# A change to a kernel

A Trainium2 kernel in raw Bass. Each change is traced through the code before it is run; then its result is given, and at the end why.

## The inputs

From the reference program:

~~~python
kernel_name = 'mk_flamingo_gated_d1_seqx_r8_996d9e'
~~~

The reference program's inputs, by name, type and shape:

~~~text
x: float32 [64, 128, 128]
ctx_768: float32 [64, 120, 96]
g_xattn: float32 [1]
g_ffn: float32 [1]
L0_xattn_Wq: float32 [128, 128]
L0_xattn_bq: float32 [128]
L0_xattn_Wk: float32 [96, 128]
L0_xattn_bk: float32 [128]
L0_xattn_Wv: float32 [96, 128]
L0_xattn_bv: float32 [128]
L0_xattn_Wo: float32 [128, 128]
L0_xattn_bo: float32 [128]
L0_ffn_n1_w: float32 [128]
L0_ffn_n2_w: float32 [128]
L0_ffn_wq: float32 [128, 128]
L0_ffn_wk: float32 [128, 128]
L0_ffn_wv: float32 [128, 128]
L0_ffn_wo: float32 [128, 128]
L0_ffn_qn_w: float32 [8]
L0_ffn_kn_w: float32 [8]
L0_ffn_gate_w: float32 [4, 128]
L0_ffn_e0_up: float32 [256, 128]
L0_ffn_e0_down: float32 [128, 256]
L0_ffn_e1_w1: float32 [256, 128]
L0_ffn_e1_w2: float32 [256, 128]
L0_ffn_e1_down: float32 [128, 256]
L0_ffn_e2_l1: float32 [256, 128]
L0_ffn_e2_l2: float32 [256, 256]
L0_ffn_e2_l3: float32 [256, 256]
L0_ffn_e2_l4: float32 [128, 256]
L0_ffn_e3_down: float32 [128, 128]
L0_ffn_e3_up: float32 [256, 128]
L0_ffn_e3_out: float32 [128, 256]
~~~

## The kernel

This version passes the check below. Parts that the changes do not touch are left out, as marked.

~~~python
from contextlib import ExitStack
import numpy as np
import concourse.bass as bass
from concourse import mybir
F32 = mybir.dt.float32
BF16 = mybir.dt.bfloat16
F32R = mybir.dt.float32r
ALU = mybir.AluOpType
ACT = mybir.ActivationFunctionType
AX = mybir.AxisListType
P = 128
SEQS = 64
KV = 120
DC = 96
H = 16
HD = 8
E = 4
HID = 256
KEEP = 32
UP = P - KEEP
G = 4
NG = SEQS // G
TOK = G * P
CT = G * KV
HT = 4
NT = H // HT
VW = HD + 1
PACK = 2
VS = PACK * VW
PAIRS = G // 2
SLOTS = 8
SPLIT = 3
HIGH_LOW = {"q": (0, 1, 0), "k": (0, 0, 1)}
LN_EPS = 1e-5
RMS_EPS = 1.1920929e-07
SCALE = float(HD) ** -0.5
MASKED = -1e30
F32_MAX = float(np.finfo(np.float32).max)
WCOLS = [("Wq", P), ("Wk", P), ("Wv", P), ("Wo", P), ("wqk", 2 * P), ("wv", P), ("wo", UP), ("gate", P),
# ... lines 40 to 42 left out
VCOLS = ["bv", "bq", "bk", "n1", "n2", "qn", "kn", "gx", "gf"]
ROWS = ["bo"]
HID_AT = {"e1": 0, "e2_l1": 2, "e0_up": 4, "e3_down": 6, "e2_l2": 0, "e2_l3": 2, "e3_up": 4}
DOWN_OF = {0: "e0_up", 1: "e1", 2: "e2_l3", 3: "e3_up"}
DOWNS = [1, 0, 2, 3]
OP = {"N": "A", "A": "A", "B": "B", "D": "B"}
RINGS = {"w": ["w0", "w1", "w2", "w3"], "s2": ["s2a", "s2b"], "pv": ["pv"], "t": ["t"]}
BANKS = ["w0", "w1", "w2", "w3", "s2a", "s2b", "pv", "t"]
def exact(part, b, first):
    return [(part, "s2", (b, c), "s2") for c in range(first, first + 2)]
def estimate(part, b):
    return [(part, "s1", (b, c), "w") for c in range(NT)]
def values(part, b):
    return [(part, "pv", (b, c), "pv" if b % 2 and c == NT - 1 else None) for c in range(NT)]
def one(part, work, index=0, ring="w"):
    return [(part, work, index, ring)]
def fill(part, name, c):
    return [(part, "fill", (name, c), "w")]
def self_attention():
    return (exact("D", 0, 0) + fill("M", "down", 1) + exact("D", 0, 2)
            + one("B", "qk", 0) + one("B", "qk", 1) + one("B", "qk", 2) + one("B", "qk", 3)
            + exact("D", 1, 0) + estimate("A", 0) + exact("D", 1, 2)
            + one("B", "squares", 0, None) + values("D", 0)
            + exact("D", 2, 0) + estimate("A", 1) + exact("D", 2, 2)
            + values("D", 1) + fill("M", "down", 0) + one("B", "sums", 0, None)
            + exact("D", 3, 0) + one("D", "oT", 0, "t") + estimate("A", 2) + exact("D", 3, 2)
            + values("D", 2) + one("D", "nT", 0, "t") + one("B", "root", 0, None))
def second_experts():
    return (fill("M", "e2_l2", 0) + one("D", "wo", 0, "t") + one("B", "scale", 0, None) + values("D", 3) + estimate("A", 3)
            + fill("M", "e2_l2", 1) + one("D", "oT", 1, "t") + fill("M", "e3_up", 0) + fill("M", "e3_up", 1)
            + one("D", "nT", 1, "t") + one("A", "mT") + fill("M", "e2_l3", 0) + one("D", "wo", 1, "t")
            + one("D", "out", 0, None) + one("D", "squares", 0, None) + one("B", "qT") + one("B", "kT")
            + fill("M", "e2_l3", 1))
def cross_attention():
    return (exact("A", 0, 0) + fill("M", "down", 2) + exact("A", 0, 2) + one("B", "v")
            + exact("A", 1, 0) + estimate("B", 0) + exact("A", 1, 2)
            + one("D", "norm", 0, None) + one("B", "init", 0, None) + one("B", "copy", 0, None) + one("A", "base", 0, None)
            + one("N", "load", 0, None) + values("A", 0)
            + exact("A", 2, 0) + estimate("B", 1) + exact("A", 2, 2)
            + values("A", 1) + fill("M", "down", 3) + one("M", "store", 0, None) + one("D", "xfT")
            + exact("A", 3, 0) + one("A", "oT", 0, "t") + estimate("B", 2) + exact("A", 3, 2)
            + one("N", "stats", 0, None) + one("N", "norm", 0, None)
            + values("A", 2) + one("D", "logits") + one("A", "nT", 0, "t"))
def first_experts():
    return (fill("D", "e1_w1", 0) + one("A", "wo", 0, "t") + values("A", 3) + fill("D", "e1_w2", 0)
            + one("D", "gates", 0, None) + one("A", "oT", 1, "t") + estimate("B", 3) + one("A", "nT", 1, "t")
            + fill("D", "e1_w1", 1) + one("A", "wo", 1, "t") + one("A", "stats", 0, None) + fill("D", "e1_w2", 1)
            + one("N", "xT") + one("D", "gates", 1, None) + one("B", "mT") + fill("D", "e2_l1", 0)
            + one("N", "q") + fill("D", "e2_l1", 1) + one("A", "norm", 0, None) + one("N", "k")
            + fill("D", "e3_down", 0) + one("D", "gates", 2, None) + fill("D", "e0_up", 0)
            + one("A", "hT") + fill("D", "e0_up", 1) + one("N", "v") + one("D", "gates", 3, None) + one("D", "gates", 4, None))
def slot_of(part, b, c):
    return (("AD".index(part) * G + b) * NT + c) % SLOTS
SCHEDULE = self_attention() + second_experts() + cross_attention() + first_experts()
def bank_of_each_use():
    at, out = dict.fromkeys(RINGS, 0), {}
    for part, work, index, ring in SCHEDULE:
        if ring:
            out[part, work, index] = RINGS[ring][at[ring] % len(RINGS[ring])]
            at[ring] += 1
    return out
BANK = bank_of_each_use()
def uses_before(parts, key=None):
    n = dict.fromkeys(BANKS, 0)
    for part, work, index, ring in SCHEDULE:
        if (part, work, index) == key:
            break
        if ring and part in parts:
            n[BANK[part, work, index]] += 1
    return n
PARTS = "NABDM"
RAMP = [(-1, "N"), (0, "NA"), (1, "NAB"), (2, "NABD")]
LOOP = (3, NG - 1)
TAIL = [(NG - 1, "ABDM"), (NG, "BDM"), (NG + 1, "DM"), (NG + 2, "M")]
class Step:
# ... lines 118 to 120 left out
        self.before = {k: uses_before(parts, k)[BANK[k]] for k in self.works if k in BANK}
        full = uses_before(PARTS)
        self.base = dict.fromkeys(BANKS, 0)
# ... lines 124 to 134 left out
    def group(self, part):
        return self.t + 1 - PARTS.index(part)
    def first(self, part):
        return self.parts != PARTS and self.group(part) == 0
    def fills(self, *key):
        return self.base[BANK[key]] + self.before[key] + 1
    def drains(self, sources, fill=None):
        uses = {}
        for key in sources:
            uses[BANK[key]] = max(uses.get(BANK[key], 0), self.before[key] + 1)
        if fill is not None:
            uses[BANK[fill]] = max(uses.get(BANK[fill], 0), self.before[fill])
        pairs = [(bank, self.base[bank] + n) for bank, n in uses.items()]
        return [(bank, n) for bank, n in pairs if not isinstance(n, int) or n > 0]
    def settled(self):
        pairs = [(bank, self.base[bank]) for bank in RINGS["w"]]
        return [(bank, n) for bank, n in pairs if not isinstance(n, int) or n > 0]
def merged(sources, free):
    waits = dict(sources)
    for bank, n in free:
        waits[bank] = n
    return list(waits.items())
def run_steps(engine, step):
    for t, parts in RAMP:
        step(Step(t, parts))
    with engine.Fori(*LOOP) as t:
        step(Step(t, PARTS))
    for t, parts in TAIL:
        step(Step(t, parts))
def build(nc, x, ctxT, weights, vcols, rows, out):
    ctx = ExitStack()
    with ctx:
        def sb(name, shape, dt=F32):
            return ctx.enter_context(nc.sbuf_tensor(name, shape, dt))
        def sem(name):
            return ctx.enter_context(nc.semaphore(name))
        psum = {b: ctx.enter_context(nc.psum_tensor(f"ps_{b}", [P, 512], F32)) for b in BANKS}
        filled = {b: sem(f"filled_{b}") for b in BANKS}
        drained = {b: sem(f"drained_{b}") for b in BANKS}
        W = sb("W", [P, sum(n for _, n in WCOLS)])
# ... lines 175 to 181 left out
        gx, gf = tg[:, 0:1], tg[:, 1:2]
        qns = sb("qns", [P, 1])
        gxbo = sb("gxbo", [P, P])
# ... lines 185 to 187 left out
        rms_eps = sb("rms_eps", [P, G])
        one = sb("one", [P, 1])
        tick = sb("tick", [P, 1])
        lower = sb("lower", [P, E * E])
        above = sb("above", [P, 1, P], BF16)
        of_head, pick = sb("of_head", [P, NT, HT]), sb("pick", [P, HT])
        xt, xn, x1, xc, x2, yb, ym, hb = (sb(n, [P, G, P]) for n in ("xt", "xn", "x1", "xc", "x2", "yb", "ym", "hb"))
        ctT = sb("ctT", [DC, CT])
        xnT, xfT = (sb(n, [P, TOK]) for n in ("xnT", "xfT"))
        hT = sb("hT", [P, TOK])
        keys = {"A": KV, "B": P}
        xf = sb("xf", [P, G, P])
        split = {o: sb("split_" + o, [P, 2, TOK], F32R) for o in "qk"}
        scratch = {p + o: nc.dram_tensor(f"scratch_{p}{o}", [P * SPLIT, TOK], F32, kind="Internal").ap() for p in "AB" for o in "qk"}
        qTb = {p: sb("qTb" + p, [P, TOK], BF16) for p in "AB"}
        kTb = {p: sb("kTb" + p, [P, G * keys[p]], BF16) for p in "AB"}
        qd = {p: sb("qd" + p, [P, HT, NT, TOK], F32R) for p in "AB"}
        kst = {p: sb("kst" + p, [P, NT, G * keys[p]], F32R) for p in "AB"}
        kd = {p: sb("kd" + p, [P, HT, G * keys[p]], BF16) for p in "AB"}
        VB = {p: sb("V" + p, [P, G * H * VS + VW]) for p in "AB"}
        V = {p: VB[p][:, VW:VW + G * H * VS].rearrange("p (n e) -> p n e", e=VS) for p in "AB"}
        mpad = {p: sb("mpad" + p, [P, P]) for p in "AB"}
        mneg = {p: mpad[p][:, 0:G * H].rearrange("p (j c b) -> p j c b", j=HT, c=NT) for p in "AB"}
        mTr = {p: sb("mT" + p, [G * H, P], F32R) for p in "AB"}
        qk = sb("qk", [P, G, 2 * P])
        rden = sb("rden", [P, 2 * H])
        on = sb("on", [P, 2 * P])
        onT = sb("onT", [P, 2 * P])
        oT = sb("oT", [P, TOK])
# ... lines 217 to 232 left out
        gates = sb("gates", [P, G, E])
        const_loaded, weights_loaded = sem("const_loaded"), sem("weights_loaded")
        a_cleared, b_cleared = sem("a_cleared"), sem("b_cleared")
        setup_pe, bias_ready = sem("setup_pe"), sem("bias_ready")
        setup_dve, setup_pool, setup_act = sem("setup_dve"), sem("setup_pool"), sem("setup_act")
        setup_pool_chain = sem("setup_pool_chain")
        x_loaded, ctx_loaded, stored = sem("x_loaded"), sem("ctx_loaded"), sem("stored")
        kd_ready = {p: sem("kd_ready" + p) for p in "AB"}
# ... lines 241 to 246 left out
        x1_copied, b_stats, b_pow, b_rs, hb_ready = (sem(n) for n in ("x1_copied", "b_stats", "b_pow", "b_rs", "hb_ready"))
        x2_ready, sq_ready, hs_ready, root_ready, hr_ready, qk_ready = (sem(n) for n in ("x2_ready", "sq_ready", "hs_ready", "root_ready", "hr_ready", "qk_ready"))
# ... lines 249 to 253 left out
        GROUP_STACKS, GROUP_M, USE_STORED = 16 * 2 * HT, 16 * HT, 16 * SPLIT
        def uses_of_split(st, part):
            g = st.group(part)
            if part == "N":
                return 0 if st.first("N") else 2 * g - 1
            return min(2 * g + 2, 2 * NG - 1) if isinstance(g, int) else 2 * g + 2
        SETUP_DVE, SETUP_POOL, SETUP_ACT = 1, 1, 1
        GATE_STEPS = 16
        CONSTANTS = 32
        block = ctx.enter_context(nc.Block())
        @block.sync
        def _(sp):
            sp.dma_start(vc[:], vcols).then_inc(const_loaded, 16)
            sp.dma_start(bo, rows).then_inc(const_loaded, 16)
            def store_split(st, part, to, o):
                key = (part, {"N": o, "B": o + "T"}[part], 0)
                sp.wait_ge(drained[BANK[key]], st.fills(*key))
                width = G * keys[to] if o == "k" else TOK
                rows3 = scratch[to + o].rearrange("(p s) t -> p s t", s=SPLIT)
                for s in range(SPLIT):
                    sp.dma_start(rows3[:, s, 0:width], split[o][:, HIGH_LOW[o][s], 0:width].bitcast(F32)).then_inc(split_stored[o], 16)
            def load_stacks(st, part, to):
                n = uses_of_split(st, part)
                sp.wait_ge(split_stored["q"], n * USE_STORED + USE_STORED)
                sp.wait_ge(split_stored["k"], n * USE_STORED + USE_STORED)
                rows = HD * SPLIT
                for j in range(HT):
                    at = slice(32 * j, 32 * j + rows)
                    q, k = (scratch[to + o].rearrange("(c j r) t -> j r c t", j=HT, r=rows)[j] for o in "qk")
                    sp.dma_start(qd[to][at, j, :, :].bitcast(F32), q).then_inc(stacks_loaded[to], 16)
                    sp.dma_start(kst[to][at, :, :].bitcast(F32), k[:, :, 0:G * keys[to]]).then_inc(stacks_loaded[to], 16)
            def step(st):
                for part, work, index in st.works:
                    g = st.group(part)
                    if (part, work) == ("N", "load"):
                        if not st.first("N"):
                            sp.wait_ge(xn_ready, g)
                            sp.wait_ge(x1_base, g)
                        sp.dma_start(xt[:], x[bass.ds(g * G, G), :, :].rearrange("b t d -> t b d")).then_inc(x_loaded, 16)
                        sp.dma_start(ctT[:], ctxT[:, bass.ds(g * CT, CT)]).then_inc(ctx_loaded, 16)
                    elif (part, work) == ("N", "k"):
                        if st.parts == "N":
                            sp.wait_ge(setup_dve, SETUP_DVE)
                        store_split(st, "N", "A", "q")
                        store_split(st, "N", "A", "k")
                        if st.parts == "N":
                            sp.wait_ge(a_cleared, 1)
                        else:
                            sp.wait_ge(filled[BANK["A", "s2", (G - 1, NT - 1)]], st.fills("A", "s2", (G - 1, NT - 1)))
                        load_stacks(st, "N", "A")
                    elif (part, work) == ("B", "kT"):
                        store_split(st, "B", "B", "q")
                        store_split(st, "B", "B", "k")
                        if st.first("B"):
                            sp.wait_ge(b_cleared, 1)
                        else:
                            sp.wait_ge(filled[BANK["D", "s2", (G - 1, NT - 1)]], st.fills("D", "s2", (G - 1, NT - 1)))
                        load_stacks(st, "B", "B")
                    elif (part, work) == ("M", "store"):
                        sp.wait_ge(drained[BANK["M", "fill", ("down", DOWNS[-1])]], st.fills("M", "fill", ("down", DOWNS[-1])))
                        sp.dma_start(out[bass.ds(g * G, G), :, :].rearrange("b t d -> t b d"), ym[:]).then_inc(stored, 16)
                    elif work == "mT":
                        sp.wait_ge(drained[BANK[part, "mT", 0]], st.fills(part, "mT", 0))
                        for j in range(HT):
                            row = 32 * j + HD * SPLIT
                            sp.dma_start(qd[part][row:row + 1, j, :, :].rearrange("p c (b q) -> p (c b) q", b=G).bitcast(F32),
                                         mTr[part][j * NT * G:(j + 1) * NT * G, :].bitcast(F32)).then_inc(m_loaded[part], 16)
            run_steps(sp, step)
            sp.wait_ge(stored, NG * 16)
        @block.gpsimd
        def _(pool):
            chain = [0]
            def link(ins):
                chain[0] += 1
                ins.then_inc(setup_pool_chain, 1)
                pool.wait_ge(setup_pool_chain, chain[0])
# ... lines 330 to 359 left out
            def step(st):
                for part, work, index in st.works:
                    g = st.group(part)
                    if (part, work) == ("N", "norm"):
                        pool.wait_ge(a_stats, g * 3 + 3)
                        pool.tensor_tensor(rsA[:], veA[:], neg_half[:], ALU.pow).then_inc(a_rstd, 1)
                    elif (part, work) == ("D", "squares"):
                        pool.wait_ge(y_ready, g + 1)
                        pool.tensor_tensor(sqM[:], x2[:], x2[:], ALU.mult).then_inc(m_sq, 1)
                    elif (part, work) == ("D", "norm"):
                        pool.wait_ge(m_ms, g * 2 + 2)
                        pool.tensor_tensor(rM[:], msM[:], neg_half[:], ALU.pow).then_inc(m_r, 1)
                    elif (part, work) == ("B", "copy"):
                        pool.wait_ge(b_stats, g * 3 + 3)
                        if not st.first("B"):
                            pool.wait_ge(y_ready, g)
                        pool.tensor_tensor(xc[:], x1[:], ones, ALU.mult).then_inc(x1_copied, 1)
                    elif (part, work) == ("A", "stats"):
                        pool.wait_ge(b_stats, g * 3 + 3)
                        pool.tensor_tensor(rB[:, 0], veB[:], neg_half[:], ALU.pow).then_inc(b_pow, 1)
                        pool.wait_ge(b_pow, g * 5 + 1)
                        pool.tensor_tensor(rB[:, 1], rB[:, 0], rB[:, 0], ALU.mult).then_inc(b_pow, 1)
                        pool.wait_ge(b_pow, g * 5 + 2)
                        pool.tensor_tensor(rB[:, 2], rB[:, 1], mvB[:, :, 1], ALU.mult).then_inc(b_pow, 1)
                        pool.wait_ge(b_pow, g * 5 + 3)
                        pool.tensor_tensor(rB[:, 3], rB[:, 2], rms_eps[:], ALU.add).then_inc(b_pow, 1)
                        pool.wait_ge(b_pow, g * 5 + 4)
                        pool.tensor_tensor(rB[:, 4], rB[:, 3], neg_half[:], ALU.pow).then_inc(b_pow, 1)
                        pool.wait_ge(b_pow, g * 5 + 5)
                        pool.tensor_tensor(rB[:, 5], rB[:, 4], rB[:, 0], ALU.mult).then_inc(b_rs, 1)
                    elif (part, work) == ("A", "base"):
                        if not st.first("A"):
                            pool.wait_ge(x2_ready, g)
                            pool.wait_ge(x1_copied, g)
                        else:
                            pool.wait_ge(kd_ready["A"], 1)
                            pool.memset(qd["B"][:].bitcast(F32), 0.0)
                            pool.memset(kst["B"][:].bitcast(F32), 1.0).then_inc(b_cleared, 1)
                            pool.wait_ge(bias_ready, 2)
                        pool.wait_ge(x_loaded, g * 16 + 16)
                        pool.tensor_tensor(x1[:], xt[:], gxbo[:].rearrange("p (a d) -> p a d", a=1).to_broadcast([P, G, P]),
                                           ALU.add).then_inc(x1_base, 1)
                    elif (part, work) == ("D", "s2") and index[1] % 2:
                        b, c = index
                        slot = slot_of(part, b, c - 1)
                        tile = probs[:, slot:slot + 2, :].rearrange("p s (h q) -> p (s h) q", h=HT)
                        for bank, n in st.drains([("D", "s2", (b, c - 1)), ("D", "s2", index)]):
# ... lines 407 to 413 left out
                    elif (part, work) == ("B", "squares"):
                        for bank, n in st.drains([("B", "qk", b) for b in range(G)]):
                            pool.wait_ge(drained[bank], n)
                        pool.tensor_tensor(sq[:], qk[:], qk[:], ALU.mult).then_inc(sq_ready, 1)
            run_steps(pool, step)
        @block.scalar
        def _(act):
# ... lines 421 to 424 left out
            def queries_or_keys(st, part, to, o, **affine):
                key = (part, {"N": o, "B": o + "T"}[part], 0)
                width = G * keys[to] if o == "k" else TOK
                bank = psum[BANK[key]][:, 0:width]
                act.wait_ge(filled[BANK[key]], st.fills(*key))
                nc.scalar.activation((qTb if o == "q" else kTb)[to][:], bank, ACT.Identity, **affine).then_inc(cast_ready[to], 1)
                n = uses_of_split(st, part)
                if not isinstance(n, int) or n > 0:
                    act.wait_ge(split_stored[o], n * USE_STORED)
                nc.scalar.activation(split[o][:, 0, 0:width], bank, ACT.Identity, **affine).then_inc(high_ready[o], 1)
            def step(st):
                for part, work, index in st.works:
# ... lines 437 to 439 left out
                    if (part, work) == ("N", "xT"):
                        act.wait_ge(full, st.fills(*key))
                        nc.scalar.activation(xnT[:], bank[:], ACT.Copy).then_inc(done, 1)
                    elif (part, work) == ("N", "q"):
# ... lines 444 to 451 left out
                    elif (part, work) == ("D", "xfT"):
                        act.wait_ge(full, st.fills(*key))
                        nc.scalar.activation(xfT[:], bank[:], ACT.Identity, scale=col["n2"]).then_inc(done, 1)
                    elif (part, work) == ("N", "v"):
                        act.wait_ge(full, st.fills(*key))
                        nc.scalar.activation(V["A"][0:KV, :, 0:HD],
                                             bank[0:KV, :].rearrange("p (n d) -> p n d", d=HD), ACT.Copy).then_inc(done, 1)
                    elif (part, work) == ("A", "hT"):
                        act.wait_ge(full, st.fills(*key))
                        nc.scalar.activation(hT[:], bank[:], ACT.Identity, scale=col["n1"]).then_inc(done, 1)
                    elif (part, work) == ("B", "qk"):
                        act.wait_ge(full, st.fills(*key))
                        nc.scalar.activation(qk[:, index, :], bank[:, 0:2 * P], ACT.Copy).then_inc(done, 1)
                    elif (part, work) == ("B", "v"):
                        act.wait_ge(full, st.fills(*key))
                        nc.scalar.activation(V["B"][:, :, 0:HD],
                                             bank[:].rearrange("p (n d) -> p n d", d=HD), ACT.Copy).then_inc(done, 1)
# ... lines 469 to 506 left out
        def _(dve):
            def statistics(src, stats_of, mv, ve, stats, g):
                for b in range(G):
                    ins = nc.vector.bn_stats(stats_of[:, b, :], src[:, b, :])
                ins.then_inc(stats, 1)
                dve.wait_ge(stats, g * 3 + 1)
                nc.vector.memset(sm[:, 4, 3:4], 0.0)
                for b in range(G):
                    ins = nc.vector.bn_aggr(mv[:, b, :], stats_of[:, b, :])
                ins.then_inc(stats, 1)
                dve.wait_ge(stats, g * 3 + 2)
                nc.vector.tensor_scalar(ve[:], mv[:, :, 1], LN_EPS, None, ALU.add).then_inc(stats, 1)
            def low_part(st, part, to, o, affine, scalar):
                key = (part, {"N": o, "B": o + "T"}[part], 0)
                width = G * keys[to] if o == "k" else TOK
                dve.wait_ge(high_ready[o], uses_of_split(st, part) + 1)
                nc.vector.scalar_tensor_tensor(out=split[o][:, 1, 0:width], in0=psum[BANK[key]][:, 0:width], scalar=scalar,
                                               in1=split[o][:, 0, 0:width].bitcast(F32), op0=affine, op1=ALU.subtract)\
                    .then_inc(drained[BANK[key]], 1)
            def block_diagonal_keys(part, to, g):
                dve.wait_ge(cast_ready[to], g * 2 + 2)
                for j in range(HT):
                    ins = nc.vector.tensor_scalar(kd[to][:, j, :], kTb[to][:], pick[:, j:j + 1], None, ALU.mult)
                ins.then_inc(kd_ready[to], 1)
            def step(st):
                for part, work, index in st.works:
# ... lines 533 to 567 left out
                    elif (part, work) == ("D", "squares"):
                        dve.wait_ge(m_sq, g + 1)
                        nc.vector.tensor_reduce(ssM[:], sqM[:], AX.X, ALU.add).then_inc(m_ms, 1)
                        dve.wait_ge(m_ms, g * 2 + 1)
                        nc.vector.tensor_scalar(msM[:], ssM[:], 1.0 / P, RMS_EPS, ALU.mult, ALU.add).then_inc(m_ms, 1)
                    elif (part, work) in (("N", "q"), ("N", "k")):
                        low_part(st, "N", "A", work, ALU.add, col["b" + work])
# ... lines 575 to 580 left out
                    elif (part, work) == ("B", "sums"):
# ... lines 582 to 584 left out
                        dve.wait_ge(hs_ready, g * 2 + 1)
                        nc.vector.tensor_scalar(hs[:], hs[:], 1.0 / HD, RMS_EPS, ALU.mult, ALU.add).then_inc(hs_ready, 1)
                    elif (part, work) == ("B", "scale"):
                        dve.wait_ge(root_ready, g + 1)
# ... lines 589 to 594 left out
                    elif (part, work) == ("D", "logits"):
                        logits = bank[:].rearrange("p (b e) -> p b e", b=G)[:, :, 0:E]
                        dve.wait_ge(full, st.fills(*key))
                        nc.vector.tensor_scalar(lg[:, 0], logits, 0.0, F32_MAX, ALU.max, ALU.min)
                        nc.vector.tensor_scalar(lg[:, 1], logits, 0.0, -F32_MAX, ALU.min, ALU.max).then_inc(done, 1)
                    elif (part, work) == ("D", "gates"):
                        choose_experts(st, g, index)
                    elif work == "s1":
                        b, c = index
                        k = keys[OP[part]]
                        dve.wait_ge(full, st.fills(*key))
                        nc.vector.tensor_reduce(mneg[OP[part]][:, :, c, b],
                                                bank[:, 0:HT * k].rearrange("p (h k) -> p h k", h=HT),
                                                AX.X, ALU.max, negate=True).then_inc(done, 1)
                    elif work == "fill" and index[0] == "e1_w2":
# ... lines 610 to 615 left out
                        nc.vector.scalar_tensor_tensor(out=tu, in0=th, scalar=1.0, in1=psum[u][:],
                                                       op0=ALU.add, op1=ALU.mult).then_inc(drained[u], 1)
                        dve.wait_ge(drained[u], st.fills("D", "fill", ("e1_w1", c)))
                        dve.wait_ge(full, st.fills(*key))
                        nc.vector.scalar_tensor_tensor(out=hid[:, HID_AT["e1"] + c, :], in0=tu, scalar=0.5, in1=bank[:],
                                                       op0=ALU.mult, op1=ALU.mult).then_inc(done, 1)
                    elif work == "fill" and index[0] == "down":
                        e = index[1]
# ... lines 624 to 630 left out
                        else:
                            for b, v in st.drains([("M", "fill", ("down", DOWNS[n - 1]))]):
                                dve.wait_ge(drained[b], v)
                        dve.wait_ge(full, st.fills(*key))
                        for b in range(G):
                            ins = nc.vector.scalar_tensor_tensor(
# ... lines 637 to 639 left out
                    elif work == "oT":
                        dve.wait_ge(full, st.fills(*key))
                        v = bank[:].rearrange("p (n w) -> p n w", w=32)[:, :, 0:VS].rearrange("p n (i e) -> p n i e", e=VW)
                        r = rden[:].rearrange("p (n i a) -> p n i a", i=PACK, a=1)
                        nc.vector.reciprocal(r, v[:, :, :, HD:VW]).then_inc(rden_ready[OP[part]], 1)
                        dve.wait_ge(rden_ready[OP[part]], g * PAIRS + index + 1)
                        nc.vector.tensor_tensor(on[:].rearrange("p (n i d) -> p n i d", i=PACK, d=HD), v[:, :, :, 0:HD],
                                                r.to_broadcast([P, 2 * H // PACK, PACK, HD]), ALU.mult).then_inc(done, 1)
                    elif work == "wo" and part == "A":
                        if index == 0:
                            dve.wait_ge(x1_base, g + 1)
                        dve.wait_ge(full, st.fills(*key))
                        two = slice(2 * index, 2 * index + 2)
                        nc.vector.scalar_tensor_tensor(out=x1[:, two, :], in0=bank[:, 0:2 * P].rearrange("p (s d) -> p s d", s=2),
                                                       scalar=gx, in1=x1[:, two, :], op0=ALU.mult, op1=ALU.add).then_inc(done, 1)
                    elif work == "wo":
                        dve.wait_ge(full, st.fills(*key))
                        two = slice(2 * index, 2 * index + 2)
                        nc.vector.tensor_tensor(x2[:, two, KEEP:P], bank[:, 0:2 * UP].rearrange("p (s d) -> p s d", s=2),
                                                x2[:, two, KEEP:P], ALU.add).then_inc(done, 1)
                    elif (part, work) == ("D", "out"):
                        for b, n in st.drains([("D", "wo", u) for u in range(PAIRS)]):
                            dve.wait_ge(drained[b], n)
                        dve.wait_ge(x1_copied, g + 1)
                        nc.vector.scalar_tensor_tensor(out=yb[:], in0=x2[:], scalar=gf, in1=xc[:],
                                                       op0=ALU.mult, op1=ALU.add).then_inc(y_ready, 1)
            def choose_experts(st, g, piece):
                n = [(0, 3, 6, 8, 12)[piece]]
                def link(ins):
                    ins.then_inc(gate_step, 1)
                    n[0] += 1
                    dve.wait_ge(gate_step, g * GATE_STEPS + n[0])
                def over_experts(a):
                    return a.rearrange("p (b a) -> p b a", a=1).to_broadcast([P, G, E])
                if piece == 0:
                    spot = BANK["D", "logits", 0]
                    dve.wait_ge(drained[spot], st.fills("D", "logits", 0))
                    link(nc.vector.tensor_tensor(lg[:, 4], lg[:, 0], lg[:, 1], ALU.add))
                    link(nc.vector.tensor_reduce(sm[:, 0], lg[:, 4], AX.X, ALU.max, negate=True))
# ... lines 679 to 711 left out
            dve.wait_ge(setup_act, SETUP_ACT)
            nc.vector.tensor_scalar(qns[:], col["qn"], SCALE, None, ALU.mult).then_inc(setup_dve, 1)
            dve.wait_ge(setup_dve, 1)
            nc.vector.memset(qd["A"][:].bitcast(F32), 0.0)
# ... lines 716 to 718 left out
        def _(pe):
# ... lines 720 to 722 left out
            pe.wait_ge(weights_loaded, 16)
            mm(psum["t"][:, 0:P], col["bv"].to_broadcast([P, P]), w["Wo"], start=True, stop=True).then_inc(setup_pe, 1)
            def transposes(st, key, of, n, sources=()):
                for b, v in st.drains(sources, key):
                    pe.wait_ge(drained[b], v)
                for b in range(n):
                    ins = nc.tensor.transpose(psum[BANK[key]][:, b * P:(b + 1) * P], of(b), identf[:])
                ins.then_inc(filled[BANK[key]], 1)
            def step(st):
                for part, work, index in st.works:
# ... lines 733 to 737 left out
                        transposes(st, key, lambda b: xn[:, b, :], G)
                    elif (part, work) == ("N", "q"):
                        for b, v in st.drains([("N", "xT", 0)], key):
                            pe.wait_ge(drained[b], v)
                        mm(bank[:], w["Wq"], xnT[:], start=True, stop=True).then_inc(done, 1)
                    elif (part, work) == ("N", "k"):
                        pe.wait_ge(ctx_loaded, g * 16 + 16)
                        for b, v in st.drains([], key):
                            pe.wait_ge(drained[b], v)
                        mm(bank[:, 0:CT], w["Wk"][0:DC, :], ctT[:], start=True, stop=True).then_inc(done, 1)
                    elif (part, work) == ("N", "v"):
                        for b, v in st.drains([], key):
                            pe.wait_ge(drained[b], v)
                        for b in range(G):
                            ins = mm(bank[0:KV, b * P:(b + 1) * P], ctT[:, b * KV:(b + 1) * KV], w["Wv"][0:DC, :],
                                     start=True, stop=True)
                        ins.then_inc(done, 1)
                    elif (part, work) == ("D", "xfT"):
# ... lines 756 to 761 left out
                            ins = mm(bank[:, b * P:b * P + E], xfT[:, b * P:(b + 1) * P], w["gate"][:, 0:E], start=True, stop=True)
                        ins.then_inc(done, 1)
                    elif (part, work) == ("A", "hT"):
                        pe.wait_ge(hb_ready, g + 1)
                        transposes(st, key, lambda b: hb[:, b, :], G)
                    elif (part, work) == ("B", "qk"):
                        for b, v in merged(st.settled() if index == 0 else [], st.drains([], key)):
                            pe.wait_ge(drained[b], v)
                        mm(bank[:, 0:2 * P], hT[:, index * P:(index + 1) * P], w["wqk"], start=True, stop=True).then_inc(done, 1)
                    elif (part, work) == ("B", "v"):
                        for b, v in st.drains([], key):
                            pe.wait_ge(drained[b], v)
                        for b in range(G):
# ... lines 775 to 780 left out
                    elif work == "s1" and index[1] == NT - 1:
                        b, p = index[0], OP[part]
                        k = keys[p]
                        if b == 0:
                            pe.wait_ge(cast_ready[p], g * 2 + 2)
                            pe.wait_ge(kd_ready[p], g + 1)
                        tiles = [(part, "s1", (b, c)) for c in range(NT)]
                        tile = [psum[BANK[t]][:, 0:HT * k].rearrange("p (h k) -> p h k", h=HT) for t in tiles]
                        for c in range(NT):
                            for bk, v in st.drains([], tiles[c]):
                                pe.wait_ge(drained[bk], v)
                            if p == "B":
                                mm(tile[c], identb[:], above[:].to_broadcast([P, HT, P]), start=True, stop=False)
                        for c in range(NT):
                            rows = slice(c * 32, c * 32 + 32)
                            mm(tile[c], qTb[p][rows, b * P:(b + 1) * P], kd[p][rows, :, b * k:(b + 1) * k],
                               start=p == "A", stop=True).then_inc(filled[BANK[tiles[c]]], 1)
                    elif work == "mT":
                        for b, v in st.drains([(part, "s1", (G - 1, NT - 1)), (part, "s1", (G - 1, NT - 2))], key):
                            pe.wait_ge(drained[b], v)
                        nc.tensor.transpose(bank[:, 0:P], mpad[OP[part]][:], identf[:]).then_inc(done, 1)
                    elif work == "s2":
# ... lines 803 to 808 left out
                        for bk, v in st.drains([], key):
                            pe.wait_ge(drained[bk], v)
                        o = bank[0:k, :].rearrange("p (h q) -> p h q", h=HT)
                        mm(o, kst[p][:, c, b * k:(b + 1) * k], qd[p][:, :, c, b * P:(b + 1) * P],
                           start=True, stop=True).then_inc(done, 1)
                    elif work == "pv":
                        b, c = index
                        p = OP[part]
                        k = keys[p]
                        last = (part, "pv", (b | 1, NT - 1))
                        sources = [(part, "s2", index)] if part == "A" else []
                        if part == "D":
                            pe.wait_ge(masked, g * (G * NT // 2) + (b * NT + c) // 2 + 1)
                        if index == (0, 0):
                            for bk, v in st.settled():
                                pe.wait_ge(drained[bk], v)
                        for bk, v in st.drains(sources, last if b % 2 == 0 and c == 0 else None):
                            pe.wait_ge(drained[bk], v)
                        r, i = divmod(c, PACK)
                        at = (b % 2) * 2 * P + r * P
                        for j in range(HT):
# ... lines 830 to 843 left out
                            ins = mm(bank[:, s * n:(s + 1) * n], onT[:, s * P:(s + 1) * P], w["Wo"] if part == "A" else w["wo"],
                                     start=True, stop=True)
                        ins.then_inc(done, 1)
                    elif work == "fill" and index[0] == "down":
                        h = DOWN_OF[index[1]]
                        if index[1] in (0, 1):
                            sources = st.settled()
                        else:
                            sources = st.drains([("M", "fill", (h, k)) for k in range(2)])
                        for b, v in merged(sources, st.drains([], key)):
                            pe.wait_ge(drained[b], v)
                        for b in range(G):
                            for k in range(2):
# ... lines 857 to 870 left out
                    elif work == "fill":
                        name, c = index
                        for b, v in st.drains([("D", "xfT", 0)], key):
                            pe.wait_ge(drained[b], v)
                        mm(bank[:], w[name][:, c * P:(c + 1) * P], xfT[:], start=True, stop=True).then_inc(done, 1)
            run_steps(pe, step)
def kernel(**inputs):
# ... lines 878 to 883 left out
    def wide(m):
        out = _np.zeros((P, m.shape[1]), m.dtype)
        out[:m.shape[0]] = m
        return out
    def chunks(m):
        return _np.concatenate([m[:P], m[P:]], axis=1)
    def packed(m):
        return m.reshape((H // (PACK * HT), PACK, HT, HD) + m.shape[1:]).swapaxes(1, 2).reshape(m.shape)
# ... lines 892 to 898 left out
    cols = {"bv": packed(a["bv"]), "bq": a["bq"], "bk": a["bk"], "n1": f["n1_w"], "n2": f["n2_w"], "qn": _np.tile(f["qn_w"], H),
            "kn": _np.tile(f["kn_w"], H), "gx": _np.repeat(i["g_xattn"], P), "gf": _np.repeat(i["g_ffn"], P)}
# ... lines 901 to 908 left out
    args = [nc.dram_tensor(f"in_{n}", v.shape, mybir.dt.from_np(v.dtype), kind="ExternalInput").ap() for n, v in arrays.items()]
    o = nc.dram_tensor("out_x", (SEQS, P, P), F32, kind="ExternalOutput").ap()
# ... lines 911 to 914 left out
~~~

## The check

Each version is built for the chip and then run in the instruction-level simulator with its race detector on. The run must end, and the outputs must be finite and agree with the reference within bounds. A version can fail by a data race, a semaphore race, a deadlock, NaN or inf, wrong values, a read of memory that it has not written, or a refusal by the build. The simulator fills memory that was never written with NaN and refuses most reads of bytes that still belong to an earlier tile.

## Change 1, to the kernel above

~~~diff
--- before.py
+++ after.py
@@ -46,7 +46,7 @@
 DOWN_OF = {0: "e0_up", 1: "e1", 2: "e2_l3", 3: "e3_up"}
 DOWNS = [1, 0, 2, 3]
 OP = {"N": "A", "A": "A", "B": "B", "D": "B"}
-RINGS = {"w": ["w0", "w1", "w2", "w3"], "s2": ["s2a", "s2b"], "pv": ["pv"], "t": ["t"]}
+RINGS = {"w": ["w0", "w1", "w2", "w3"], "s2": ["s2a", "s2b"], "f": ["s2a", "s2b"], "pv": ["pv"], "t": ["t"]}
 BANKS = ["w0", "w1", "w2", "w3", "s2a", "s2b", "pv", "t"]
 def exact(part, b, first):
     return [(part, "s2", (b, c), "s2") for c in range(first, first + 2)]
@@ -56,41 +56,41 @@
     return [(part, "pv", (b, c), "pv" if b % 2 and c == NT - 1 else None) for c in range(NT)]
 def one(part, work, index=0, ring="w"):
     return [(part, work, index, ring)]
-def fill(part, name, c):
-    return [(part, "fill", (name, c), "w")]
+def fill(part, name, c, ring="f"):
+    return [(part, "fill", (name, c), ring)]
+def down(e):
+    return fill("M", "down", e, "w")
 def self_attention():
-    return (exact("D", 0, 0) + fill("M", "down", 1) + exact("D", 0, 2)
+    return (one("N", "load", 0, None) + exact("D", 0, 0) + down(1) + exact("D", 0, 2)
             + one("B", "qk", 0) + one("B", "qk", 1) + one("B", "qk", 2) + one("B", "qk", 3)
             + exact("D", 1, 0) + estimate("A", 0) + exact("D", 1, 2)
             + one("B", "squares", 0, None) + values("D", 0)
             + exact("D", 2, 0) + estimate("A", 1) + exact("D", 2, 2)
-            + values("D", 1) + fill("M", "down", 0) + one("B", "sums", 0, None)
+            + values("D", 1) + down(0) + one("B", "sums", 0, None) + one("N", "stats", 0, None)
             + exact("D", 3, 0) + one("D", "oT", 0, "t") + estimate("A", 2) + exact("D", 3, 2)
             + values("D", 2) + one("D", "nT", 0, "t") + one("B", "root", 0, None))
 def second_experts():
-    return (fill("M", "e2_l2", 0) + one("D", "wo", 0, "t") + one("B", "scale", 0, None) + values("D", 3) + estimate("A", 3)
-            + fill("M", "e2_l2", 1) + one("D", "oT", 1, "t") + fill("M", "e3_up", 0) + fill("M", "e3_up", 1)
+    return (fill("M", "e2_l2", 0) + one("D", "wo", 0, "t") + one("B", "scale", 0, None) + fill("M", "e2_l2", 1)
+            + values("D", 3) + estimate("A", 3) + one("D", "oT", 1, "t") + fill("M", "e3_up", 0) + fill("M", "e3_up", 1)
             + one("D", "nT", 1, "t") + one("A", "mT") + fill("M", "e2_l3", 0) + one("D", "wo", 1, "t")
             + one("D", "out", 0, None) + one("D", "squares", 0, None) + one("B", "qT") + one("B", "kT")
-            + fill("M", "e2_l3", 1))
+            + fill("M", "e2_l3", 1) + one("N", "norm", 0, None))
 def cross_attention():
-    return (exact("A", 0, 0) + fill("M", "down", 2) + exact("A", 0, 2) + one("B", "v")
+    return (exact("A", 0, 0) + down(2) + exact("A", 0, 2) + one("B", "v") + one("N", "xT")
             + exact("A", 1, 0) + estimate("B", 0) + exact("A", 1, 2)
-            + one("D", "norm", 0, None) + one("B", "init", 0, None) + one("B", "copy", 0, None) + one("A", "base", 0, None)
-            + one("N", "load", 0, None) + values("A", 0)
+            + one("D", "norm", 0, None) + one("B", "init", 0, None) + one("B", "copy", 0, None) + values("A", 0)
             + exact("A", 2, 0) + estimate("B", 1) + exact("A", 2, 2)
-            + values("A", 1) + fill("M", "down", 3) + one("M", "store", 0, None) + one("D", "xfT")
+            + values("A", 1) + down(3) + one("M", "store", 0, None) + one("D", "xfT")
             + exact("A", 3, 0) + one("A", "oT", 0, "t") + estimate("B", 2) + exact("A", 3, 2)
-            + one("N", "stats", 0, None) + one("N", "norm", 0, None)
             + values("A", 2) + one("D", "logits") + one("A", "nT", 0, "t"))
 def first_experts():
-    return (fill("D", "e1_w1", 0) + one("A", "wo", 0, "t") + values("A", 3) + fill("D", "e1_w2", 0)
-            + one("D", "gates", 0, None) + one("A", "oT", 1, "t") + estimate("B", 3) + one("A", "nT", 1, "t")
-            + fill("D", "e1_w1", 1) + one("A", "wo", 1, "t") + one("A", "stats", 0, None) + fill("D", "e1_w2", 1)
-            + one("N", "xT") + one("D", "gates", 1, None) + one("B", "mT") + fill("D", "e2_l1", 0)
-            + one("N", "q") + fill("D", "e2_l1", 1) + one("A", "norm", 0, None) + one("N", "k")
-            + fill("D", "e3_down", 0) + one("D", "gates", 2, None) + fill("D", "e0_up", 0)
-            + one("A", "hT") + fill("D", "e0_up", 1) + one("N", "v") + one("D", "gates", 3, None) + one("D", "gates", 4, None))
+    return (fill("D", "e1_w1", 0, "w") + one("A", "wo", 0, "t") + fill("D", "e1_w2", 0, "w") + values("A", 3)
+            + one("D", "gates", 0, None) + fill("D", "e1_w1", 1, "w") + one("A", "oT", 1, "t") + fill("D", "e1_w2", 1, "w")
+            + one("A", "nT", 1, "t") + fill("D", "e2_l1", 0) + one("A", "wo", 1, "t") + one("A", "stats", 0, None)
+            + one("N", "base", 0, None) + estimate("B", 3) + fill("D", "e2_l1", 1) + one("N", "q") + fill("D", "e3_down", 0)
+            + one("D", "gates", 1, None) + one("B", "mT") + one("N", "v") + one("N", "k") + one("A", "norm", 0, None)
+            + fill("D", "e0_up", 0) + one("D", "gates", 2, None) + fill("D", "e0_up", 1)
+            + one("A", "hT") + one("D", "gates", 3, None) + one("D", "gates", 4, None))
 def slot_of(part, b, c):
     return (("AD".index(part) * G + b) * NT + c) % SLOTS
 SCHEDULE = self_attention() + second_experts() + cross_attention() + first_experts()
@@ -146,8 +146,8 @@
             uses[BANK[fill]] = max(uses.get(BANK[fill], 0), self.before[fill])
         pairs = [(bank, self.base[bank] + n) for bank, n in uses.items()]
         return [(bank, n) for bank, n in pairs if not isinstance(n, int) or n > 0]
-    def settled(self):
-        pairs = [(bank, self.base[bank]) for bank in RINGS["w"]]
+    def settled(self, *rings):
+        pairs = [(bank, self.base[bank]) for ring in rings for bank in RINGS[ring]]
         return [(bank, n) for bank, n in pairs if not isinstance(n, int) or n > 0]
 def merged(sources, free):
     waits = dict(sources)
@@ -191,7 +191,7 @@
         lower = sb("lower", [P, E * E])
         above = sb("above", [P, 1, P], BF16)
         of_head, pick = sb("of_head", [P, NT, HT]), sb("pick", [P, HT])
-        xt, xn, x1, xc, x2, yb, ym, hb = (sb(n, [P, G, P]) for n in ("xt", "xn", "x1", "xc", "x2", "yb", "ym", "hb"))
+        xt, xb, xn, x1, xc, x2, yb, ym, hb = (sb(n, [P, G, P]) for n in ("xt", "xb", "xn", "x1", "xc", "x2", "yb", "ym", "hb"))
         ctT = sb("ctT", [DC, CT])
         xnT, xfT = (sb(n, [P, TOK]) for n in ("xnT", "xfT"))
         hT = sb("hT", [P, TOK])
@@ -289,6 +289,7 @@
                         if not st.first("N"):
                             sp.wait_ge(xn_ready, g)
                             sp.wait_ge(x1_base, g)
+                            sp.wait_ge(kd_ready["A"], g)
                         sp.dma_start(xt[:], x[bass.ds(g * G, G), :, :].rearrange("b t d -> t b d")).then_inc(x_loaded, 16)
                         sp.dma_start(ctT[:], ctxT[:, bass.ds(g * CT, CT)]).then_inc(ctx_loaded, 16)
                     elif (part, work) == ("N", "k"):
@@ -363,6 +364,10 @@
                     if (part, work) == ("N", "norm"):
                         pool.wait_ge(a_stats, g * 3 + 3)
                         pool.tensor_tensor(rsA[:], veA[:], neg_half[:], ALU.pow).then_inc(a_rstd, 1)
+                        if st.first("N"):
+                            pool.wait_ge(kd_ready["A"], 1)
+                            pool.memset(qd["B"][:].bitcast(F32), 0.0)
+                            pool.memset(kst["B"][:].bitcast(F32), 1.0).then_inc(b_cleared, 1)
                     elif (part, work) == ("D", "squares"):
                         pool.wait_ge(y_ready, g + 1)
                         pool.tensor_tensor(sqM[:], x2[:], x2[:], ALU.mult).then_inc(m_sq, 1)
@@ -387,17 +392,14 @@
                         pool.tensor_tensor(rB[:, 4], rB[:, 3], neg_half[:], ALU.pow).then_inc(b_pow, 1)
                         pool.wait_ge(b_pow, g * 5 + 5)
                         pool.tensor_tensor(rB[:, 5], rB[:, 4], rB[:, 0], ALU.mult).then_inc(b_rs, 1)
-                    elif (part, work) == ("A", "base"):
-                        if not st.first("A"):
-                            pool.wait_ge(x2_ready, g)
-                            pool.wait_ge(x1_copied, g)
+                    elif (part, work) == ("N", "base"):
+                        pool.wait_ge(x_loaded, g * 16 + 16)
+                        if st.first("N"):
+                            pool.wait_ge(bias_ready, 2)
                         else:
-                            pool.wait_ge(kd_ready["A"], 1)
-                            pool.memset(qd["B"][:].bitcast(F32), 0.0)
-                            pool.memset(kst["B"][:].bitcast(F32), 1.0).then_inc(b_cleared, 1)
-                            pool.wait_ge(bias_ready, 2)
-                        pool.wait_ge(x_loaded, g * 16 + 16)
-                        pool.tensor_tensor(x1[:], xt[:], gxbo[:].rearrange("p (a d) -> p a d", a=1).to_broadcast([P, G, P]),
+                            last = ("A", "wo", PAIRS - 1)
+                            pool.wait_ge(drained[BANK[last]], st.fills(*last))
+                        pool.tensor_tensor(xb[:], xt[:], gxbo[:].rearrange("p (a d) -> p a d", a=1).to_broadcast([P, G, P]),
                                            ALU.add).then_inc(x1_base, 1)
                     elif (part, work) == ("D", "s2") and index[1] % 2:
                         b, c = index
@@ -648,10 +650,12 @@
                     elif work == "wo" and part == "A":
                         if index == 0:
                             dve.wait_ge(x1_base, g + 1)
+                            if not st.first("A"):
+                                dve.wait_ge(x1_copied, g)
                         dve.wait_ge(full, st.fills(*key))
                         two = slice(2 * index, 2 * index + 2)
                         nc.vector.scalar_tensor_tensor(out=x1[:, two, :], in0=bank[:, 0:2 * P].rearrange("p (s d) -> p s d", s=2),
-                                                       scalar=gx, in1=x1[:, two, :], op0=ALU.mult, op1=ALU.add).then_inc(done, 1)
+                                                       scalar=gx, in1=xb[:, two, :], op0=ALU.mult, op1=ALU.add).then_inc(done, 1)
                     elif work == "wo":
                         dve.wait_ge(full, st.fills(*key))
                         two = slice(2 * index, 2 * index + 2)
@@ -765,7 +769,7 @@
                         pe.wait_ge(hb_ready, g + 1)
                         transposes(st, key, lambda b: hb[:, b, :], G)
                     elif (part, work) == ("B", "qk"):
-                        for b, v in merged(st.settled() if index == 0 else [], st.drains([], key)):
+                        for b, v in merged(st.settled("w") if index == 0 else [], st.drains([], key)):
                             pe.wait_ge(drained[b], v)
                         mm(bank[:, 0:2 * P], hT[:, index * P:(index + 1) * P], w["wqk"], start=True, stop=True).then_inc(done, 1)
                     elif (part, work) == ("B", "v"):
@@ -820,7 +824,7 @@
                         if part == "D":
                             pe.wait_ge(masked, g * (G * NT // 2) + (b * NT + c) // 2 + 1)
                         if index == (0, 0):
-                            for bk, v in st.settled():
+                            for bk, v in st.settled("w"):
                                 pe.wait_ge(drained[bk], v)
                         for bk, v in st.drains(sources, last if b % 2 == 0 and c == 0 else None):
                             pe.wait_ge(drained[bk], v)
@@ -847,7 +851,7 @@
                     elif work == "fill" and index[0] == "down":
                         h = DOWN_OF[index[1]]
                         if index[1] in (0, 1):
-                            sources = st.settled()
+                            sources = st.settled("w", "f")
                         else:
                             sources = st.drains([("M", "fill", (h, k)) for k in range(2)])
                         for b, v in merged(sources, st.drains([], key)):
~~~

### Trace

1. Hunks in the diff's order.
 - `RINGS` gains `"f": ["s2a", "s2b"]`, the same two PSUM banks as `"s2"`.
 - `fill` defaults to ring `f`; `down` stays on `w`; the schedule is reordered. `N load`, `N stats`, `N norm` and `N xT` move earlier, `A base` becomes `N base`, and `N v` moves from after to before `N k`.
 - `settled(*rings)` takes ring names.
 - New SBUF tile `xb`.
 - SP `N load` gains a wait on `kd_ready["A"]`.
 - Pool `N norm` takes over the clearing of `qd["B"]` and `kst["B"]`, with `b_cleared`.
 - Pool `N base` writes `xb`, with waits on `x_loaded`, `bias_ready` or `drained` of the last A `wo`; the waits on `x2_ready` and `x1_copied` go.
 - DVE A `wo` waits `x1_copied` and reads `xb`.
 - PE `qk`, `pv` and `down` name the rings they settle.

2. Does sharing s2a/s2b between two rings break the counts? `bank_of_each_use` keeps one position per ring name, and is evaluated once for one schedule pass. The f uses are e2_l2 (2), e3_up (2), e2_l3 (2), e2_l1 (2), e3_down (1), e0_up (2): 11, beginning on s2a. The s2 uses are 32. `uses_before` counts `n[BANK[...]]` by bank and not by ring, so a fill after the 16 D exact tiles sees 8 earlier uses of s2a in a full pass. `drains([], key)` then waits for all of those. An odd 11 only leaves the two banks with different totals, and `full` is a per-bank count. The mapping restarts on every pass. Counts agree.

3. Do PE fills on those banks respect the previous reader? The generic fill waits `st.drains([("D", "xfT", 0)], key)`, where the `fill` argument contributes `self.before[fill]`, the number of prior uses. `s2` waits `st.drains([], key)`. Each new writer of the bank therefore waits for its last drain.

4. `down(1)` and `down(0)` read hidden tiles written by the previous pass. For e = 1 (`e1`) and e = 0 (`e0_up`), `settled("w", "f")` waits for the pass's base on w0 to w3, s2a and s2b. That covers `e1_w2` on w and `e0_up` on f from the preceding pass. For e = 2 and 3, `drains` names the exact fills. `merged` lets a later count replace a base count, and is larger or equal for the same bank. These are covered. `pv` and `qk` settle `w`, where `N v` and `A hT` still sit.

5. `xb`: the producer is Pool `N base`, `pool.tensor_tensor(xb[:], xt[:], ...)`, with `x1_base` at g + 1. The DVE reader waits `x1_base, g + 1` at index 0. Rewriting `xb` for group g + 1 waits for `drained[BANK[("A","wo",1)]]` in the same step, the read of the old group. First trip, t = -1: `st.first("N")` is true, so `bias_ready` 2 is waited instead. All operands are SBUF, legal for GpSimd.

6. `x1`: DVE now overwrites it directly after `x1_copied >= g`. The old code also held Pool on `x2_ready, g`. The reader at `B init` is in left-out lines; if it runs on DVE, queue order plus earlier semaphores may cover it. This stays unresolved and carries no weight.

7. Reuse of `xt` and `ctT` by the earlier `N load`. Step t loads group t + 1. SP waits `xn_ready, g`, `x1_base, g` and `kd_ready["A"], g`. The last comes after `dve.wait_ge(cast_ready[to], g * 2 + 2)`, after the ACT cast of `N k`, after PE's `filled` for `N k`. `N v` is issued before `N k` on PE, and the Trainium skill's TensorE page says matmuls start and complete in program order, so both reads of `ctT` are over. The overwrite side closes with the added wait.

8. The other side of `ctT`: is the load complete before its first reader? SP issues
 `sp.dma_start(xt[:], ...).then_inc(x_loaded, 16)`
 `sp.dma_start(ctT[:], ...).then_inc(ctx_loaded, 16)`.
 On PE the printed `N k` branch has `pe.wait_ge(ctx_loaded, g * 16 + 16)`. The `N v` branch has only `for b, v in st.drains([], key): pe.wait_ge(drained[b], v)` and then reads `ctT[:, b * KV:(b + 1) * KV]`. Before the change the order was `N q`, `N k`, ..., `N v`, so the wait at `k` covered `v`. The new order is `one("N", "v") + one("N", "k")`.

9. Trip t = -1, parts "N": PE runs xT, q, v, k. Group 0. `xT` depends on `xn`, hence on `x_loaded` and the statistics. `q` waits on the drain of `xT`. `v` waits on its bank's earlier drain, if any. Then four matmuls read `ctT`. Only afterwards does PE wait `ctx_loaded >= 16`. Could `x_loaded >= 16` imply the context arrived? The `ctT` DMA is issued after the `xt` one and has its own semaphore; the DMA page of the Trainium skill gives order only through a DMA's own completion semaphore at its full count. No implication.

10. Middle trip, t = 10, group 11: the `ctT` DMA is issued at the start of the step, and PE's latest `ctx_loaded` wait was for group 10, value 176, while 192 is needed. SP waits between the load and `N v` concern `drained`, `filled`, `split_stored` and `stored`; none observes `ctx_loaded`. The PE lines 733 to 737 hold the head of the branch and `xT`, left out; the printed `N k` branch owning this wait indicates that it is the one place. Last load, t = NG - 2, group 63: the same gap. In practice the data has probably landed long before, since statistics, norm, transposes and `q` lie between, so values could well come out right even without that wait.

11. Pool `N norm` at t = -1: after `a_rstd` is incremented, Pool waits `kd_ready["A"] >= 1`. That needs xn, xT, q, v, k, the casts and DVE's key expansion, none of which waits on a later Pool item: `x1_base` is first read by A `wo` at t = 0. `b_cleared` precedes its SP use at `B kT`. No cycle. SP at t = 0 waits `x1_base >= 1`, produced by Pool in t = -1 after the memsets. That also progresses.

12. Weighing: bank sharing, `xb` and the overwrite of `ctT` are ordered by lines quoted above. The read of `ctT` by `N v` has lost its wait on `ctx_loaded` through reordering, and in the first step nothing else stands in for it. A race detector should report the DMA write against the PE read at group 0. A read of NaN-filled bytes would need a very late DMA, which is less likely; `x1` against `B init` is a lesser possibility of the same kind. The forecast is a data race on `ctT`.

Verdict before the run: it fails with a data race (chance of passing: 6 in 100).

### Result

The version failed with a data race.

~~~text
RaceCondition: Single-core race (core 0)
READ(ctT) without proper synchronization with prior op WRITE(ctT) that updates ctx_loaded to 16, but this READ only waited on ctx_loaded >= 0. The prior op is SDMA packets on HWDGE queue of SP (qSPDynamicHW) engines 0,1,2,3,4,5,6,7,8,9,10,11,12,13,14,15 (#3 on engine 0).
Prior Instruction I-55 :  SP DMACopy out=[dt.float32@ctT_set:[[480, 96], [1, 480]]] in=[dt.float32@in_ctxT_set:[[7680, 96], [1, 480]]] queue=qSPDynamicHW mode=Copy oob_is_err=True cce_op=AluOpType.bypass single_packet=False ant_dge_precooked=True  update:S[ctx_loaded]+=16
Current Instruction I-3246 :  PE Matmult out=[dt.float32@ps_w1_set:[[512, 120], [1, 128]]] in=[dt.float32@W_set+256:[[4320, 96], [1, 128]], dt.float32@ctT_set:[[480, 96], [1, 120]]] start_tensor_calc=True stop_tensor_calc=True tile_size=(128, 128) tile_position=(0, 0) 
~~~

## Trying a fix

Steps 8 to 10 found it. The message's DMACopy into ctT raises ctx_loaded to 16; Matmult I-3246 into ps_w1, 120 partitions from 96 rows, is the first of `N v`, with ctx_loaded waited only to 0. The repair moves no schedule entry: `N v` needs `g * 16 + 16` itself. `N k`, the other ctT reader, has it.

~~~diff
--- before.py
+++ after.py
@@ -751,4 +751,5 @@
                         mm(bank[:, 0:CT], w["Wk"][0:DC, :], ctT[:], start=True, stop=True).then_inc(done, 1)
                     elif (part, work) == ("N", "v"):
+                        pe.wait_ge(ctx_loaded, g * 16 + 16)
                         for b, v in st.drains([], key):
                             pe.wait_ge(drained[b], v)
~~~

The wait holds all four `N v` matmuls until the group's context load has landed, and the later `N k` wait stays true. SP issues that load at the start of the step, behind `kd_ready["A"]` of the previous group, so no cycle arises. No count or space changes. The remaining risk is a fault the first one hid: a left-out reader of `x1`, or a left-out consumer of the shared s2 banks. In-order engines together with the waits in place likely cover both. Chance of passing: 86 in 100.

The patched version passed the check.

The run confirms that one PE wait at `N v` is enough for the check; the version was not run on a chip. The patch cures the fault and keeps the new schedule and `xb`. It gives up only the freedom of the `N v` matmuls to start before the context load lands, which their data needs anyway. The wait kept at `N k` is redundant. The other hunks passed together, and no run proves one of them alone.

## Why change 1 failed

The rule comes from the Trainium skill's DMA page: the writes of two DMAs are not ordered with each other, and a DMA's data is known to have landed once its own semaphore has the full increment. The `xt` load therefore gives no cover through `x_loaded`.

Before the change, `N k` came first on PE, and its wait covered the later `N v` through the engine's in-order stream. A chip is exposed too: nothing holds the matmul back if the context lands late. At group 0 the work in between makes that unlikely in time, but orders nothing (not run on a chip).

The trace in hindsight. The forecast before the first run was right, and step 8 decided it by comparing the waits of the `N v` and `N k` branches after the reorder. Step 10 says "Last load, t = NG - 2, group 63"; `NG` is 64 // 4 = 16, so t = 14 and the group is 15. Step 10 also lists `stored` among SP's waits between the load and `N v`; SP waits on it only after `run_steps`. Step 11 says "`x1_base` is first read by A `wo` at t = 0"; SP's `N load` at t = 0 comes earlier in the schedule, as the step's own later sentence shows. Steps 6 and 10 leaned on left-out lines. Step 6's doubt over `x1` stands unchanged in the patched version, so the check found no fault there.

To carry over. When a schedule reorder swaps two consumers of one DMA-loaded buffer on an engine, check that the wait on that DMA's semaphore stands before whichever consumer now comes first.
